# A change to a kernel

A Trainium2 kernel in raw Bass. Each change is traced through the code before it is run; then its result is given, and at the end why.

## The inputs

From the reference program:

~~~python
kernel_name = 'mk_metaformer_d2_conv_nchw256_r2_ea43e9'
~~~

The reference program's inputs, by name, type and shape:

~~~text
x: float32 [8, 128, 64, 64]
L0_conv_w1: float32 [32, 128]
L0_conv_b1: float32 [32]
L0_conv_bn_gamma: float32 [32]
L0_conv_bn_beta: float32 [32]
L0_conv_bn_mean: float32 [32]
L0_conv_bn_var: float32 [32]
L0_conv_w2: float32 [196, 32]
L0_conv_b2: float32 [196]
L0_ffn_gate_w: float32 [128, 8]
L0_ffn_gate_b: float32 [8]
L0_ffn_w1: float32 [8, 128, 512]
L0_ffn_b1: float32 [8, 512]
L0_ffn_w2: float32 [8, 512, 128]
L0_ffn_b2: float32 [8, 128]
L1_conv_weight: float32 [128, 128, 3, 3]
L1_conv_bias: float32 [128]
L1_ffn_W_gat: float32 [128, 16]
L1_ffn_att_src: float32 [4, 4]
L1_ffn_att_dst: float32 [4, 4]
L1_ffn_b_gat: float32 [16]
L1_ffn_ln_gamma: float32 [16]
L1_ffn_ln_beta: float32 [16]
L1_ffn_W1: float32 [4, 128, 256]
L1_ffn_b1: float32 [4, 256]
L1_ffn_W2: float32 [4, 256, 128]
L1_ffn_b2: float32 [4, 128]
L1_ffn_edge_index: int32 [2, 524288]
~~~

## The kernel

This version passes the check below. Parts that the changes do not touch are left out, as marked.

~~~python
from contextlib import ExitStack
import numpy as np
import concourse.bass as bass
from concourse import mybir
ALU = mybir.AluOpType
ACT = mybir.ActivationFunctionType
AX = mybir.AxisListType
F32 = mybir.dt.float32
BF16 = mybir.dt.bfloat16
I32 = mybir.dt.int32
P = 128
B, H, W = 8, 64, 64
HW = H * W
M = B * HW
TILES = HW // P
NT = 512
# ... lines 17 to 20 left out
OUT = 5
IN = OUT + KS - 1
# ... lines 23 to 30 left out
NEDGE = 16 * M
# ... lines 32 to 35 left out
COUNT1 = FE - B * COUNT0
E0, F0 = 8, 512
CAP = -(-5 * M // (4 * E0))
SLOTS = E0 * CAP
# ... lines 40 to 113 left out
class EdgeCount:
# ... lines 115 to 136 left out
    def load(self, sp, i):
        sp.dma_start(self.raw[:, 0], self.dst[:, bass.ts(i, self.C)]).then_inc(self.loaded, 16)
# ... lines 139 to 164 left out
def involution_and_routing(nc, passed, x, x1, xb, keep, edges, ln, ident, w):
    slots_all, gates_all = keep
    with ExitStack() as ctx:
        sb = lambda n, s, d: ctx.enter_context(nc.sbuf_tensor(f"a_{n}", s, d))
        sem = lambda n: ctx.enter_context(nc.semaphore(n))
        bank = [ctx.enter_context(nc.psum_tensor(f"a_bank{i}", [P, NT], F32)) for i in range(8)]
# ... lines 171 to 193 left out
        R = lambda n, d=F32: sb(n, [P, TILES, E0], d)
# ... lines 195 to 200 left out
        ln.use([bank[0][:], bank[1][:]], bank[2])
# ... lines 202 to 249 left out
        hist = EdgeCount(nc, sb, sem, dst[:, 0:B * COUNT0], counts, bank[0][:, 0:NHI], COUNT0, len(order), "cnta")
        LAG = 3
        def sums(act, i, v):
            a, (b0, b1) = v // 3, cols[v % 3]
            act.wait_ge(sum_psum, NS * i + (v + 1))
            for g in range(G):
# ... lines 256 to 259 left out
                last = nc.scalar.copy(dst, src)
# ... lines 261 to 263 left out
        def _(sp):
# ... lines 265 to 275 left out
            with sp.Fori(0, B) as i:
# ... lines 277 to 279 left out
                sp.dma_start(x1[i], xs[:]).then_inc(x1_stored, 16)
                sp.wait_ge(ln.centred, 2 * LT * i + 2 * LT)
                sp.wait_ge(x1_stored, 16 * i + 16)
                sp.sem_inc(passed, 1)
            sp.dma_start(x1[B], xs[:]).then_inc(x1_stored, 16)
            sp.wait_ge(x1_stored, 16 * (B + 1))
        @block.gpsimd
        def _(pool):
            pool.sem_inc(ht_free, 1)
            nc.gpsimd.memset(xp[:], 0.0).then_inc(setup, 1)
            ln.constants(pool)
# ... lines 291 to 301 left out
            with pool.Fori(0, B) as i:
                pool.wait_ge(ln.normed, 2 * LT * i + LT)
                for a in range(PR):
                    if a >= 2:
                        pool.wait_ge(patch_psum, NX4 * i + (PR * (a - 1) - 1) // 4 + 1)
                    pool.sem_inc(passed, 1)
                    rows = xp[:, OUT * a:OUT * a + IN]
                    nc.gpsimd.tensor_copy(
                        xq[a % 2].rearrange("p (b r c) -> p b r c", r=IN, c=IN),
                        bass.AP(tensor=rows.tensor, offset=rows.offset,
                                ap=[list(rows.ap[0]), [OUT, PR], [PI, IN], [1, IN]])).then_inc(patch_rows, 1)
# ... lines 313 to 315 left out
                pool.sem_inc(passed, 1)
                for t in range(TILES):
                    nc.gpsimd.indirect_dma_start(
                        xb, bass.IndirectOffsetOnAxis(ap=sidx[:, t:t + 1], axis=0), ht[:, t], None,
# ... lines 320 to 323 left out
        def _(pe):
            pe.wait_ge(setup, 7)
            pe.wait_ge(ln.made, 5)
            pe.wait_ge(setup_v, 5)
            pe.wait_ge(consts, 96)
            with pe.Fori(0, B) as i:
                pe.wait_ge(loaded, 16 * i + 16)
                ln.tensor(pe, xs, 2 * i)
                for t in range(LT):
                    pe.wait_ge(ln.normed, 2 * LT * i + (t + 1))
# ... lines 334 to 350 left out
                def transposed(u):
# ... lines 352 to 355 left out
                    for z in range(4 * u, min(4 * u + 4, NP)):
                        a, b = z // PR, z % PR
                        mm = nc.tensor.transpose(bank[4 + u % 2][0:KIN, (z % 4) * P:(z % 4 + 1) * P],
                                                 xq[a % 2][:, b * KIN:(b + 1) * KIN], ident[:])
# ... lines 360 to 396 left out
                ln.tensor(pe, xs, 2 * i + 1)
                pe.wait_ge(ln.normed, 2 * LT * i + 2 * LT)
                for t in range(LT):
                    if t >= 4:
                        pe.wait_ge(tok_act, LT * i + (t - 3))
                    for k in range(4):
                        mm = nc.tensor.transpose(bank[t % 4][:, k * P:(k + 1) * P],
                                                 xc[:, t * NT + k * P:t * NT + (k + 1) * P], ident[:])
# ... lines 405 to 415 left out
        def _(act):
# ... lines 417 to 420 left out
            with act.Fori(0, B) as i:
                act.wait_ge(loaded, 16 * i + 16)
                ln.scalar(act, xc, eps6, 2 * i)
# ... lines 424 to 446 left out
                ln.scalar(act, xc, eps5, 2 * i + 1)
# ... lines 448 to 454 left out
        def _(dve):
# ... lines 456 to 479 left out
            with dve.Fori(0, B) as i:
                hist.begin(dve, i)
                dve.wait_ge(loaded, 16 * i + 16)
                ln.vector(dve, xs, xc, lambda t: xp[:, 3 + 8 * t:11 + 8 * t, 3:3 + W], 2 * i)
# ... lines 484 to 493 left out
                def link(ins):
                    n[0] += 1
                    ins.then_inc(chain, 1)
                    dve.wait_ge(chain, K * i + n[0])
# ... lines 498 to 513 left out
                ln.vector(dve, xs, xc, lambda t: xc[:, t * NT:(t + 1) * NT].rearrange("p (r w) -> p r w", w=W),
# ... lines 515 to 548 left out
                nc.vector.tensor_copy(slots_all[:, bass.ts(i, TILES)], sg[:])
                nc.vector.tensor_tensor(gates_all[:, bass.ts(i, TILES)], prb[:], kept[:], ALU.mult)
# ... lines 551 to 556 left out
def experts(nc, passed, xb, yb, v, edges, ident, w):
# ... lines 558 to 560 left out
    with ExitStack() as ctx:
        sb = lambda n, s, d=F32: ctx.enter_context(nc.sbuf_tensor(f"b_{n}", s, d))
        sem = lambda n: ctx.enter_context(nc.semaphore(f"b_{n}"))
        bank = [ctx.enter_context(nc.psum_tensor(f"b_bank{i}", [P, NT], F32)) for i in range(8)]
# ... lines 565 to 575 left out
        hist = EdgeCount(nc, sb, sem, dst[:, B * COUNT0:], counts, bank[7][:, 0:NHI], COUNT1 // turns, TURN, "cntb",
# ... lines 577 to 589 left out
        yn = yb.rearrange("(n p k) d -> n p k d", p=P, k=4)
# ... lines 591 to 595 left out
        def _(sp):
# ... lines 597 to 600 left out
            with sp.Fori(0, E0 // 2) as i:
# ... lines 602 to 613 left out
                sp.sem_inc(passed, 1)
# ... lines 615 to 620 left out
        def _(pe):
            with pe.Fori(0, E0 // 2) as i:
                def turn(t):
# ... lines 624 to 626 left out
                    for k in range(4):
                        mm = nc.tensor.transpose(bank[t % 2][:, k * P:(k + 1) * P], tok[:, t % 4, k], ident[:])
# ... lines 629 to 662 left out
        def _(act):
            with act.Fori(0, E0 // 2) as i:
# ... lines 665 to 679 left out
                                             bias=b1[:, t // STEPS, f:f + 1]).then_inc(up_ready, 1)
                    if t >= 1:
                        store(act, i, t - 1)
                store(act, i, TURN - 1)
                for s in range(2):
                    act.wait_ge(y_stored[s], 16 * (TURN // 2) * i + 16 * (TURN // 2))
                    act.sem_inc(passed, 1)
        @block.vector
        def _(dve):
            hist.first(dve)
            with dve.Fori(0, E0 // 2) as i:
                hist.begin(dve, i)
                for t in range(TURN):
                    hist.make(dve, i, t)
                    if t % STEPS == 0:
                        dve.wait_ge(wload[t // STEPS], 64 * i + 64)
                    dve.wait_ge(down_psum, TURN * i + (t + 1))
                    if t >= 2:
                        dve.wait_ge(y_stored[t % 2], 16 * (TURN // 2) * i + 16 * (t // 2))
                    nc.vector.tensor_tensor(y[:, t % 2], bank[5 + t % 2][:].rearrange("p (k d) -> p k d", d=P),
                                            b2[:, t // STEPS].unsqueeze(1).broadcast_to([P, 4, P]),
                                            ALU.add).then_inc(y_ready, 1)
                hist.end(dve, i)
                for s in range(2):
                    dve.wait_ge(y_stored[s], 16 * (TURN // 2) * i + 16 * (TURN // 2))
NTL = M // P
K3 = 3
PC = W + K3 - 1
# ... lines 708 to 714 stand in the diff
        sem = lambda n: ctx.enter_context(nc.semaphore(f"c_{n}"))
        bank = [ctx.enter_context(nc.psum_tensor(f"c_bank{i}", [P, NT], F32)) for i in range(8)]
        xs = sb("xs", [P, HW])
        xc = sb("xc", [P, HW])
        xp = sb("xp", [P, PC, PC])
        yt = sb("yt", [P, TILES, P])
        yg = sb("yg", [P, TILES, P])
        yc = sb("yc", [P, TILES, P])
        mask = sb("mask", [P, TILES, P], I32)
        rl = sb("rl", [P, 2, NT])
        w9 = sb("w9", [P, K3 * K3, P])
        bias = sb("bias", [P, 1])
        wg = sb("wg", [P, HF + 2 * NH])
        att = sb("att", [P, 2, HF])
        prod = sb("prod", [P, 2, HF])
        zero = sb("zero", [P, 1])
        tr = sb("tr", [P, TILES, ROW])
        td = sb("td", [P, TILES, NH])
        sidx = sb("sidx", [P, TILES], I32)
        gate = sb("gate", [P, TILES])
        eps6 = sb("eps6", [P, 1])
        eps5 = sb("eps5", [P, 1])
        ln.use([bank[0][:], bank[1][:]], bank[2])
        RUN = 2 * B
        fidx = sb("fidx", [P, TILES], I32)
        spread = sem("spread")
        td_free = sem("td_free")
        consts, setup, setup_v = sem("consts"), sem("setup"), sem("setup_v")
        loaded = sem("loaded")
        slots_copied = sem("slots_copied")
        gathered = sem("gathered")
        clean = sem("clean")
        y_psum = sem("y_psum")
        x2_ready = sem("x2_ready")
        conv_psum = sem("conv_psum")
        conv_act = sem("conv_act")
# ... lines 751 to 756 stand in the diff
        NSTORE = 3
        block = ctx.enter_context(nc.Block())
        hn_d = hn.rearrange("(i t) p n -> i p t n", t=LT)
        rows_d = rows.rearrange("(i t p) c -> i p t c", p=P, t=TILES)
        adst_d = adst.rearrange("(i t p) c -> i p t c", p=P, t=TILES)
        @block.sync
        def _(sp):
            for dst, src in ((w9[:], w["conv"]), (bias[:], w["conv_b"]), (wg[:, 0:HF], w["gat"]),
                             (att[:, 0], w["att_src"].broadcast_to([P, HF])),
                             (att[:, 1], w["att_dst"].broadcast_to([P, HF]))):
                sp.dma_start(dst, src).then_inc(consts, 16)
            sp.dma_start(xs[:], x1[0]).then_inc(loaded, 16)
            with sp.Fori(0, B) as i:
                sp.wait_ge(x3_ready, LT * i + LT)
                sp.sem_inc(passed, 1)
                sp.dma_start(x3[i], xs[:]).then_inc(x3_stored, 16)
                sp.wait_ge(ln.centred, LT * RUN + 2 * LT * i + 2 * LT)
                sp.sem_inc(passed, 1)
                sp.wait_ge(x3_stored, 16 * i + 16)
                sp.sem_inc(passed, 1)
                sp.dma_start(xs[:], x1[i + 1]).then_inc(loaded, 16)
                sp.wait_ge(ln.normed, LT * RUN + 2 * LT * i + 2 * LT)
                sp.sem_inc(passed, 1)
                sp.dma_start(hn_d[i], xc[:].rearrange("p (t n) -> p t n", n=NT)).then_inc(stored, 16)
                sp.wait_ge(table_ready, 5 * i + 5)
                sp.sem_inc(passed, 1)
                sp.dma_start(rows_d[i], tr[:]).then_inc(stored, 16)
                sp.dma_start(adst_d[i], td[:]).then_inc(stored, 16)
                sp.wait_ge(stored, 16 * NSTORE * i + 16 * NSTORE)
                sp.sem_inc(buffers_free, 1)
            sp.wait_ge(loaded, 16 * (B + 1))
        @block.gpsimd
        def _(pool):
            for t, value in ((xp, 0.0), (eps6, 1e-6), (eps5, 1e-5), (zero, 0.0)):
                nc.gpsimd.memset(t[:], value).then_inc(setup, 1)
            def gather():
                for t in range(TILES):
                    nc.gpsimd.indirect_dma_start(yt[:, t], None, yb,
                                                 bass.IndirectOffsetOnAxis(ap=sidx[:, t:t + 1], axis=0)
# ... lines 796 to 800 left out
            with pool.Fori(0, B) as i:
                pool.wait_ge(clean, 7 * i + 2)
                pool.wait_ge(slots_copied, i + 2)
                pool.sem_inc(passed, 1)
                gather()
                pool.wait_ge(table_ready, 5 * i + 5)
                pool.sem_inc(passed, 1)
                for t in range(TILES):
                    nc.gpsimd.indirect_dma_start(v, bass.IndirectOffsetOnAxis(ap=fidx[:, t:t + 1], axis=0),
                                                 td[:, t], None, bounds_check=NEDGE - 1, oob_is_err=False
# ... lines 811 to 813 left out
            pool.wait_ge(gathered, 16 * TILES * (B + 1))
        @block.tensor
        def _(pe):
            pe.wait_ge(setup, 4)
            pe.wait_ge(consts, 80)
            pe.wait_ge(setup_v, 5)
            with pe.Fori(0, B) as i:
                pe.wait_ge(clean, 7 * i + 7)
                for t in range(LT):
                    if t >= 4:
                        pe.wait_ge(x2_ready, LT * i + (t - 3))
                    for k in range(4):
                        mm = nc.tensor.transpose(bank[t % 4][:, k * P:(k + 1) * P], yc[:, 4 * t + k], ident[:])
                    mm.then_inc(y_psum, 1)
                pe.wait_ge(x2_ready, LT * i + LT)
                ln.tensor(pe, xs, RUN + 2 * i)
                for t in range(LT):
                    pe.wait_ge(ln.normed, LT * RUN + 2 * LT * i + min(t + 2, LT))
                    if t >= 2:
                        pe.wait_ge(conv_act, LT * i + (t - 1))
                    for k in range(K3 * K3):
                        a, b = k // K3, k % K3
                        mm = nc.tensor.matmul(bank[4 + t % 2][:], w9[:, k], xp[:, 8 * t + a:8 * t + a + 8, b:b + W],
                                              start=(k == 0), stop=(k == K3 * K3 - 1))
                    mm.then_inc(conv_psum, 1)
                pe.wait_ge(x3_ready, LT * i + LT)
                ln.tensor(pe, xs, RUN + 2 * i + 1)
                pe.wait_ge(ln.normed, LT * RUN + 2 * LT * i + 2 * LT)
                C = HF + 2 * NH
                for q in range(2):
                    for t in range(TILES // 2):
                        z = q * TILES // 2 + t
                        mm = nc.tensor.matmul(bank[6 + q][:, t * C:(t + 1) * C], xc[:, z * P:(z + 1) * P], wg[:],
# ... lines 847 to 852 stand in the diff
            act.wait_ge(consts, 80)
            with act.Fori(0, B) as i:
                ln.scalar(act, xc, eps6, RUN + 2 * i)
                for t in range(LT):
                    act.wait_ge(conv_psum, LT * i + (t + 1))
                    if t >= 2:
                        act.wait_ge(x3_ready, LT * i + (t - 1))
# ... lines 860 to 865 stand in the diff
                nc.vector.tensor_copy(sidx[:], slots_all[:, bass.ts(j + 1, TILES)]).then_inc(slots_copied, 1)
                nc.vector.tensor_copy(gate[:], gates_all[:, bass.ts(j, TILES)]).then_inc(clean, 1)
            elif k == 1:
                dve.wait_ge(clean, 7 * j + 1)
                nc.vector.tensor_tensor(yg[:], yt[:], gate[:].unsqueeze(2).broadcast_to([P, TILES, P]),
                                        ALU.mult).then_inc(clean, 1)
            elif k == 2:
                dve.wait_ge(clean, 7 * j + 2)
                nc.vector.tensor_scalar(yc[:], yg[:], 1e4, -1e4, ALU.min, ALU.max).then_inc(clean, 1)
                nc.vector.tensor_scalar(mask[:], yg[:], 0.0, 0.0, ALU.mult, ALU.is_equal).then_inc(clean, 1)
            elif k == 3:
                dve.wait_ge(clean, 7 * j + 4)
                dve.sem_inc(passed, 1)
                nc.vector.copy_predicated(yc[:], mask[:], yg[:]).then_inc(clean, 1)
            elif k == 4:
                dve.wait_ge(clean, 7 * j + 5)
                nc.vector.tensor_tensor(mask[:], yg[:], yg[:], ALU.not_equal).then_inc(clean, 1)
            elif k == 5:
                dve.wait_ge(clean, 7 * j + 6)
                dve.sem_inc(passed, 1)
                nc.vector.copy_predicated(yc[:].rearrange("p a b -> p (a b)"), mask[:].rearrange("p a b -> p (a b)"),
                                          zero[:].broadcast_to([P, TILES * P])).then_inc(clean, 1)
        @block.vector
        def _(dve):
            dve.wait_ge(setup, 4)
            nc.vector.memset(gates_all[:, NTL:], 0.0)
            nc.vector.memset(slots_all[:, NTL:], 0).then_inc(setup_v, 1)
            dve.wait_ge(consts, 80)
            for k in range(2):
                nc.vector.tensor_tensor(prod[:, k], wg[:, 0:HF], att[:, k], ALU.mult).then_inc(setup_v, 1)
            dve.wait_ge(setup_v, 3)
            for k in range(2):
                nc.vector.tensor_reduce(wg[:, HF + NH * k:HF + NH * (k + 1)],
# ... lines 899 to 903 left out
            with dve.Fori(0, B) as i:
# ... lines 905 to 910 left out
                ln.vector(dve, xs, xc, lambda t: xp[:, 1 + 8 * t:9 + 8 * t, 1:1 + W], RUN + 2 * i)
# ... lines 912 to 916 left out
                ln.vector(dve, xs, xc, lambda t: xc[:, t * NT:(t + 1) * NT].rearrange("p (r w) -> p r w", w=W),
                          RUN + 2 * i + 1)
                dve.wait_ge(td_free, i + 1)
                nc.vector.tensor_copy(fidx[:], first_i[:, bass.ts(i, TILES)]).then_inc(table_ready, 1)
                for q in range(2):
                    dve.wait_ge(table_psum, 2 * i + (q + 1))
                    src = bank[6 + q][:, 0:TILES // 2 * (HF + 2 * NH)].rearrange("p (t c) -> p t c", c=HF + 2 * NH)
                    h = slice(q * TILES // 2, (q + 1) * TILES // 2)
                    nc.vector.tensor_copy(tr[:, h], src[:, :, 0:ROW]).then_inc(table_ready, 1)
                    nc.vector.tensor_copy(td[:, h], src[:, :, ROW:]).then_inc(table_ready, 1)
N = M
LF = FE.bit_length() - 1
RES = HF + 2 * NH
BIG = 1e30
def sort_edges(nc, src, dst, srcs, dsts, cont, ident):
    with ExitStack() as ctx:
        sb = lambda n, s, d=F32: ctx.enter_context(nc.sbuf_tensor(f"s_{n}", s, d))
        sem = lambda n: ctx.enter_context(nc.semaphore(f"s_{n}"))
        bank = [ctx.enter_context(nc.psum_tensor(f"s_bank{i}", [P, NT], F32)) for i in range(8)]
# ... lines 936 to 943 left out
        for k in range(1, LF + LP + 1):
            if k >= LF:
                steps.append(("sign", k, 0))
            if k > LF:
                steps.append(("turn", 0, 0))
                steps += [("rows", k, j - LF) for j in range(k - 1, LF - 1, -1)]
                steps.append(("turn", 1, 0))
            steps += [("both" if k < LF else "rows", k, j) for j in range(min(k, LF) - 1, -1, -1)]
# ... lines 952 to 980 left out
        def _(pe):
            for t, (back, a) in enumerate(turns):
                pe.wait_ge(turn_in, t + 1)
                for q in range(NTURN):
                    if t:
                        pe.wait_ge((turn_act, turn_dve)[q % 2], (NTURN // 2) * (t - 1) + q // 2 + 1)
                    for z in range(4):
# ... lines 988 to 990 left out
                        mm = nc.tensor.transpose(bank[q][:, z * P:(z + 1) * P], blk, ident[:])
                    mm.then_inc(turn_psum, 1)
        @block.scalar
        def _(act):
            for t in range(len(turns)):
                for q in range(0, NTURN, 2):
                    act.wait_ge(turn_psum, NTURN * t + q + 1)
                    nc.scalar.copy(bank_dst(t, q), bank[q][:].rearrange("p (b q) -> p b q", b=4)
                                   ).then_inc(turn_act, 1)
        @block.vector
        def _(dve):
# ... lines 1002 to 1017 left out
            for kind, k, j in steps:
# ... lines 1019 to 1037 left out
                elif kind == "rows":
# ... lines 1039 to 1063 left out
def node_ranges(nc, counts, ends, endtab, ident):
    last_i, first_i, has = ends
    with ExitStack() as ctx:
        sb = lambda n, s, d=F32: ctx.enter_context(nc.sbuf_tensor(f"h_{n}", s, d))
        sem = lambda n: ctx.enter_context(nc.semaphore(f"h_{n}"))
        ps = [ctx.enter_context(nc.psum_tensor(f"h_ps{i}", [P, NT], F32)) for i in range(2)]
        cum, tot = sb("cum", [P, NTL]), sb("tot", [P, NTL])
        endc, tmp = sb("endc", [P, NTL]), sb("tmp", [P, NTL])
# ... lines 1072 to 1090 left out
        def _(pe):
            pe.wait_ge(made, 3)
            nc.tensor.matmul(ps[0][:, 0:NTL], lower[:], counts[:], start=True, stop=True)
            nc.tensor.matmul(ps[0][:, NTL:2 * NTL], ones[:], counts[:], start=True, stop=True).then_inc(sums, 1)
            pe.wait_ge(chain, 4)
            for q in range(2):
                mm = nc.tensor.transpose(ps[1][:, q * P:(q + 1) * P], endc[:, q * P:(q + 1) * P], ident[:])
            mm.then_inc(sums, 1)
        @block.vector
        def _(dve):
            n = [0]
            def link(ins):
                n[0] += 1
                ins.then_inc(chain, 1)
                dve.wait_ge(chain, n[0])
            dve.wait_ge(sums, 1)
            link(nc.vector.tensor_copy(tot[:], ps[0][:, NTL:2 * NTL]))
            link(nc.vector.tensor_tensor_scan(cum[:], tot[:], tot[:], 0.0, ALU.add, ALU.bypass))
            link(nc.vector.tensor_tensor(cum[:], cum[:], tot[:], ALU.subtract))
            link(nc.vector.tensor_tensor(endc[:], cum[:], ps[0][:, 0:NTL], ALU.add))
            link(nc.vector.tensor_scalar(has[:], counts[:], 1.0, None, ALU.min))
            link(nc.vector.tensor_scalar(tmp[:], endc[:], -1.0, 0.0, ALU.add, ALU.max))
            link(nc.vector.tensor_copy(last_i[:, 0:NTL], tmp[:]))
            link(nc.vector.tensor_tensor(cum[:], endc[:], counts[:], ALU.subtract))
            link(nc.vector.tensor_scalar(tmp[:], has[:], -2.0 * NEDGE, 2.0 * NEDGE, ALU.mult, ALU.add))
            link(nc.vector.tensor_tensor(cum[:], cum[:], tmp[:], ALU.add))
            link(nc.vector.tensor_copy(first_i[:], cum[:]))
# ... lines 1118 to 1121 left out
def partition_starts(nc, adst, dsts, v):
    with ExitStack() as ctx:
        d0 = ctx.enter_context(nc.sbuf_tensor("v_d0", [P, 1], I32))
        a0 = ctx.enter_context(nc.sbuf_tensor("v_a0", [P, NH], F32))
# ... lines 1126 to 1134 left out
        def _(pool):
            pool.wait_ge(loaded, 16)
            nc.gpsimd.indirect_dma_start(a0[:], None, adst, bass.IndirectOffsetOnAxis(ap=d0[:], axis=0)
                                         ).then_inc(got, 16)
COMP = HF + NH
class Chain:
    def __init__(self, eng, sem, base=0):
        self.eng, self.sem, self.base, self.n = eng, sem, base, 0
# ... lines 1143 to 1149 left out
def edge_states(nc, passed, rows, srcs, cont, v, res, hn, ys, w):
# ... lines 1151 to 1153 left out
    with ExitStack() as ctx:
        sb = lambda n, s, d=F32: ctx.enter_context(nc.sbuf_tensor(f"e_{n}", s, d))
        sem = lambda n: ctx.enter_context(nc.semaphore(f"e_{n}"))
# ... lines 1157 to 1159 left out
        vd = sb("vd", [P, 2, U, NH])
        row = sb("row", [P, 2, U, ROW])
        neg = sb("neg", [P, U])
        dst = sb("dst", [P, 1 + U, NH])
        mx = sb("mx", [P, 1 + U, NH])
        score = sb("score", [P, U, NH])
        lrel = sb("lrel", [P, U, NH])
        dx = sb("dx", [P, 2, U, NH])
        ex = sb("ex", [P, 2, U, NH])
        msg = sb("msg", [P, U, NH, NE])
# ... lines 1170 to 1177 left out
        bank = [ctx.enter_context(nc.psum_tensor(f"e_bank{i}", [P, NT], F32)) for i in range(8)]
# ... lines 1179 to 1193 left out
        res_c = res.rearrange("(p n u) c -> n p u c", p=P, u=U)
        block = ctx.enter_context(nc.Block())
        @block.sync
        def _(sp):
# ... lines 1198 to 1206 left out
            for s in range(2):
                sp.dma_start(h[:, s], hn[s]).then_inc(h_loaded[s], 16)
            with sp.Fori(0, TURNS - 1) as i:
                for s in range(2):
                    flags(i, s)
                for s in range(2):
                    sp.wait_ge(up_psum, NF1 * TURN * i + NF1 * STEP * (s + 1))
                    sp.sem_inc(passed, 1)
                    sp.dma_start(h[:, s], hn[2 * i + 2 + s]).then_inc(h_loaded[s], 16)
# ... lines 1216 to 1244 left out
        def _(act):
# ... lines 1246 to 1249 left out
            with act.Fori(0, TURNS) as i:
# ... lines 1251 to 1257 left out
                for s in range(2):
# ... lines 1259 to 1268 left out
                    act.dma_start(ys[2 * i + s], y[:, s]).then_inc(y_stored[s], 16)
# ... lines 1270 to 1277 left out
        def _(pool):
            pool.sem_inc(rows_free, 2)
            with pool.Fori(0, TURNS) as i:
                for s in range(2):
                    pool.wait_ge(rows_free, 2 * i + s + 1)
                    pool.wait_ge(idx_ready, 2 * i + s + 1)
                    pool.sem_inc(passed, 1)
                    for u in range(U):
                        nc.gpsimd.indirect_dma_start(row[:, s, u], None, rows,
                                                     bass.IndirectOffsetOnAxis(ap=idx[:, s, u:u + 1], axis=0)
# ... lines 1288 to 1291 left out
        def _(dve):
# ... lines 1293 to 1302 left out
            with dve.Fori(0, TURNS) as i:
                for s in range(2):
# ... lines 1305 to 1310 left out
                    for h in range(NH):
# ... lines 1312 to 1316 left out
                    nc.vector.tensor_copy(idx[:, s], allidx[:, bass.ds((2 * i + s + 2) * U, U)]
                                          ).then_inc(idx_ready, 1)
                    link(nc.vector.tensor_tensor(score[:], row[:, s, :, HF:], dst[:, 1:], ALU.add))
                    link(nc.vector.scalar_tensor_tensor(out=lrel[:], in0=score[:], scalar=0.2, in1=score[:],
                                                        op0=ALU.mult, op1=ALU.max))
                    for h in range(NH):
# ... lines 1323 to 1325 left out
                    link(nc.vector.tensor_tensor(dx[:, 0], mx[:, 0:U], neg[:].unsqueeze(2).broadcast_to([P, U, NH]),
# ... lines 1327 to 1332 left out
                    link(nc.vector.tensor_tensor(msg[:], row[:, s, :, 0:HF].rearrange("p u (h e) -> p u h e", e=NE),
                                                 ex[:, 1].unsqueeze(3).broadcast_to([P, U, NH, NE]), ALU.mult))
                    dve.sem_inc(rows_free, 1)
                    for c in range(COMP):
                        h = c // NE if c < HF else c - HF
                        add = msg[:, :, c // NE, c % NE] if c < HF else ex[:, 1, :, h]
# ... lines 1339 to 1345 left out
def join_partitions(nc, res, dsts, endtab, ident):
    with ExitStack() as ctx:
        sb = lambda n, s, d=F32: ctx.enter_context(nc.sbuf_tensor(f"j_{n}", s, d))
        sem = lambda n: ctx.enter_context(nc.semaphore(f"j_{n}"))
        ps = ctx.enter_context(nc.psum_tensor("j_ps", [P, NT], F32))
        pb = ctx.enter_context(nc.psum_tensor("j_pb", [P, NT], F32))
        ends = sb("ends", [P, RES])
# ... lines 1353 to 1357 left out
        x3 = sb("x3", [P, 3, COMP])
# ... lines 1359 to 1373 left out
        def _(sp):
            slow = dict(allow_slow_non_contiguous=True)
            sp.dma_start(ends[:], res.rearrange("(p f) c -> p f c", p=P)[:, FE - 1]).then_inc(loaded, 16)
# ... lines 1377 to 1381 left out
        def _(pool):
# ... lines 1383 to 1385 left out
            nc.gpsimd.indirect_dma_start(place[:], None, endtab, bass.IndirectOffsetOnAxis(ap=gi[:, 0:1], axis=0)
                                         ).then_inc(got, 16)
            pool.wait_ge(asked, 2)
            nc.gpsimd.indirect_dma_start(rr[:], None, res, bass.IndirectOffsetOnAxis(ap=gi[:, 0:1], axis=0)
                                         ).then_inc(got, 16)
            pool.wait_ge(asked, 3)
            nc.gpsimd.indirect_dma_start(res, bass.IndirectOffsetOnAxis(ap=gi[:, 1:2], axis=0), new[:], None,
# ... lines 1393 to 1395 left out
        def _(pe):
            pe.wait_ge(made, 2)
            pe.wait_ge(exps, 1)
            for k in range(3):
                mm = nc.tensor.transpose(ps[0:COMP, k * P:(k + 1) * P], x3[:, k], ident[:])
            mm.then_inc(turned, 1)
            pe.wait_ge(exps, 3)
            nc.tensor.transpose(pb[:, 0:COMP], xc[:, 0:P], ident[0:COMP, 0:COMP])
            nc.tensor.transpose(pb[:, COMP:2 * COMP], mc[:, 0:P], ident[0:COMP, 0:COMP]).then_inc(turned, 1)
# ... lines 1405 to 1411 left out
        def _(dve):
# ... lines 1413 to 1418 left out
            nc.vector.tensor_copy(x3[:, 0], ends[:, 0:COMP])
            nc.vector.tensor_copy(by_head(x3[:, 1, 0:HF]), ends[:, COMP:].unsqueeze(2).broadcast_to([P, NH, NE]))
            nc.vector.tensor_copy(x3[:, 1, HF:], ends[:, COMP:])
            nc.vector.tensor_copy(x3[:, 2], df[:, 0:1].broadcast_to([P, COMP])).then_inc(exps, 1)
# ... lines 1423 to 1431 left out
            link(nc.vector.tensor_tensor(dx[:, 0], dx[:, 0], mc[:, 1:], ALU.subtract))
            nc.vector.tensor_tensor(dx[:, 1], t3[:, 1], mc[:, 1:], ALU.subtract).then_inc(exps, 1)
            dve.wait_ge(exped, 1)
            link(nc.vector.tensor_tensor(dx[:, 1], dx[:, 1], t3[:, 0], ALU.mult))
            nc.vector.tensor_tensor_scan(xc[:, 1:], dx[:, 0], dx[:, 1], 0.0, ALU.mult, ALU.add).then_inc(exps, 1)
            dve.wait_ge(got, 16)
            link(nc.vector.tensor_copy(pf[:, 0:1], place[:]))
            link(nc.vector.tensor_copy(pf[:, 1:2], first[:]))
            link(nc.vector.tensor_scalar(pf[:, 0:1], pf[:, 0:1], -1.0, None, ALU.add))
            nc.vector.tensor_copy(gi[:, 0:1], pf[:, 0:1]).then_inc(asked, 1)
            link(nc.vector.tensor_tensor(pf[:, 1:2], pf[:, 0:1], pf[:, 1:2], ALU.subtract))
            link(nc.vector.tensor_scalar(pf[:, 1:2], pf[:, 1:2], float(FE), None, ALU.is_lt))
            link(nc.vector.tensor_tensor(pf[:, 2:3], df[:, 1:2], df[:, 2:3], ALU.is_equal))
            link(nc.vector.tensor_tensor(pf[:, 1:2], pf[:, 1:2], pf[:, 2:3], ALU.mult))
            link(nc.vector.tensor_scalar(pf[:, 1:2], pf[:, 1:2], -2.0 * NEDGE, 2.0 * NEDGE, ALU.mult, ALU.add))
            link(nc.vector.tensor_tensor(pf[:, 0:1], pf[:, 0:1], pf[:, 1:2], ALU.add))
            nc.vector.tensor_copy(gi[:, 1:2], pf[:, 0:1])
            dve.wait_ge(turned, 2)
            link(nc.vector.tensor_copy(fr[:], pb[:, 0:2 * COMP].rearrange("p (k c) -> p k c", k=2)))
            dve.wait_ge(got, 32)
            nc.vector.tensor_copy(by_head(d2[:, 0, 0:HF]), rr[:, COMP:].unsqueeze(2).broadcast_to([P, NH, NE]))
            link(nc.vector.tensor_copy(d2[:, 0, HF:], rr[:, COMP:]))
            link(nc.vector.tensor_tensor(mn[:], d2[:, 0], fr[:, 1], ALU.max))
            link(nc.vector.tensor_tensor(d2[:, 0], d2[:, 0], mn[:], ALU.subtract))
            nc.vector.tensor_tensor(d2[:, 1], fr[:, 1], mn[:], ALU.subtract).then_inc(exps, 1)
            dve.wait_ge(exped, 2)
            link(nc.vector.tensor_tensor(new[:, 0:COMP], rr[:, 0:COMP], d2[:, 0], ALU.mult))
            link(nc.vector.tensor_tensor(d2[:, 1], d2[:, 1], fr[:, 0], ALU.mult))
# ... lines 1460 to 1466 stand in the diff
    GT = max(GROUPS) * TILES
    with ExitStack() as ctx:
        sb = lambda n, s, d=F32: ctx.enter_context(nc.sbuf_tensor(f"f_{n}", s, d))
        sem = lambda n: ctx.enter_context(nc.semaphore(f"f_{n}"))
        wide = [ctx.enter_context(nc.psum_tensor(f"f_wide{i}", [P, 2, NT], F32)) for i in range(2)]
        bank = [ctx.enter_context(nc.psum_tensor(f"f_bank{i}", [P, NT], F32)) for i in range(2)]
        xo = sb("xo", [P, 2, HW])
        ye = sb("ye", [P, RING, NE, NT])
        prod = sb("prod", [P, 2, NE, NT])
        acc = sb("acc", [P, 2, 2, NT])
        gt = sb("gt", [P, 2, K1, P])
        pick = sb("pick", [P, LT, NE])
# ... lines 1479 to 1486 stand in the diff
        es_, mh_, mn_, d0_, d1_, den_ = (F4(n) for n in ("es", "mh", "mn", "d0", "d1", "den"))
        agg_ = sb("agg", [P, GT, HF])
# ... lines 1489 to 1495 stand in the diff
        gates_ready, gates_psum, gates_turned = sem("gates_ready"), sem("gates_psum"), sem("gates_turned")
        spread, scaled = sem("spread"), sem("scaled")
        halved, summed = sem("halved"), sem("summed")
        out_ready = sem("out_ready")
        stored = [sem(f"stored{s}") for s in range(2)]
        STEPS = B * LT
        first = [sum(GROUPS[:k]) for k in range(len(GROUPS))]
        group_of = [k for k, size in enumerate(GROUPS) for _ in range(size)]
# ... lines 1504 to 1511 stand in the diff
                if r >= RING:
                    sp.wait_ge(scaled, 2 * (r - RING + 1))
                sp.dma_start(ye[:, r % RING], ys[r]).then_inc(y_loaded[r % RING], 16)
        @block.gpsimd
        def _(pool):
            nc.gpsimd.iota(e4[:], pattern=[[1, NE]], base=-NE, channel_multiplier=0,
                           allow_small_or_imprecise_dtypes=True).then_inc(made, 1)
            for n in range(B):
                if n >= AHEAD:
                    pool.wait_ge(out_ready, LT * (n - AHEAD + 1))
                for t in range(n * TILES, (n + 1) * TILES):
                    nc.gpsimd.indirect_dma_start(st[:, t], None, res,
                                                 bass.IndirectOffsetOnAxis(ap=last_i[:, t:t + 1], axis=0)
                                                 ).then_inc(got[group_of[n]], 16)
            for k, size in enumerate(GROUPS):
                pool.wait_ge(got[k], 16 * TILES * size)
        @block.tensor
        def _(pe):
            def gates(n):
                pe.wait_ge(gates_ready, group_of[n] + 1)
                if n >= 2:
                    pe.wait_ge(gates_turned, n - 1)
                nc.tensor.transpose(bank[n % 2][:, 0:P], g[:, n * TILES:(n + 1) * TILES].rearrange(
                    "p t e -> p (t e)"), ident[:]).then_inc(gates_psum, 1)
            def share(r):
                n, t = divmod(r, LT)
                if t == 0:
# ... lines 1539 to 1547 left out
            for r in range(STEPS):
                n, t = divmod(r, LT)
                if t == 0:
                    gates(n)
                share(r)
        @block.scalar
        def _(act):
            def load(n):
                act.dma_start(xo[:, n % 2], x3[n]).then_inc(x_loaded[n % 2], 16)
            def gates(k):
# ... lines 1558 to 1576 left out
            for n in range(B):
                if n in first:
                    gates(group_of[n])
                    turned(n)
                if n and n + 1 < B:
                    act.wait_ge(stored[(n - 1) % 2], 16 * ((n - 1) // 2 + 1))
                    load(n + 1)
                if n + 1 < B and n + 1 not in first:
# ... lines 1585 to 1587 left out
            for s in range(2):
                act.wait_ge(stored[s], 16 * (B // 2))
        @block.vector
        def _(dve):
            tt, ts = nc.vector.tensor_tensor, nc.vector.tensor_scalar
            heads = lambda a: a.rearrange("p t (h e) -> p t h e", e=NE)
            link = Chain(dve, chain)
            def scale(r, h):
                dve.wait_ge(spread, 2 * r + h + 1)
                if h == 0:
                    dve.wait_ge(y_loaded[r % RING], 16 * (r // RING + 1))
                    if r >= 2:
                        dve.wait_ge(halved, r - 1)
                tt(prod[:, r % 2, 2 * h:2 * h + 2], ye[:, r % RING, 2 * h:2 * h + 2], wide[h][:],
                   ALU.mult).then_inc(scaled, 1)
            def halve(r):
                dve.wait_ge(scaled, 2 * r + 2)
                if r >= 2:
                    dve.wait_ge(out_ready, r - 1)
                tt(acc[:, r % 2], prod[:, r % 2, 0:2], prod[:, r % 2, 2:4], ALU.add).then_inc(halved, 1)
            def whole(r):
                dve.wait_ge(halved, r + 1)
                tt(acc[:, r % 2, 0], acc[:, r % 2, 0], acc[:, r % 2, 1], ALU.add).then_inc(summed, 1)
            def out(r):
                n, t = divmod(r, LT)
                dve.wait_ge(summed, r + 1)
                if t == 0:
                    dve.wait_ge(x_loaded[n % 2], 16 * (n // 2 + 1))
                c = slice(t * NT, (t + 1) * NT)
                tt(xo[:, n % 2, c], xo[:, n % 2, c], acc[:, r % 2, 0], ALU.add).then_inc(out_ready, 1)
            def node_gates(k):
                T = GROUPS[k] * TILES
                c = slice(first[k] * TILES, (first[k] + GROUPS[k]) * TILES)
                es, mh, mn, d0, d1, den, agg, tmp, hb, mean, var, m1, m2, i1 = (
                    a[:, 0:T] for a in (es_, mh_, mn_, d0_, d1_, den_, agg_, tmp_, hb_, mean_, var_, m1_, m2_, i1_))
                A4, A16 = [P, T, NH], [P, T, HF]
                per_node = lambda a, s=A4: a.unsqueeze(2).broadcast_to(s)
# ... lines 1625 to 1631 stand in the diff
                link(tt(mh, st[:, c, COMP:], per_node(hs), ALU.mult))
                link(tt(mh, mh, per_node(hb), ALU.add))
                link(tt(mn, mh, es, ALU.max))
                link(tt(d0, mh, mn, ALU.subtract))
                tt(d1, es, mn, ALU.subtract).then_inc(asks, 1)
                dve.wait_ge(exped, 3 * k + 1)
                link(tt(den, st[:, c, HF:COMP], d0, ALU.mult))
                link(tt(den, den, d1, ALU.add))
# ... lines 1640 to 1646 stand in the diff
                link(nc.vector.tensor_reduce(mean, agg, AX.X, ALU.add))
                link(ts(mean, mean, 1.0 / HF, None, ALU.mult))
                link(tt(agg, agg, per_node(mean, A16), ALU.subtract))
                link(tt(tmp, agg, agg, ALU.mult))
                link(nc.vector.tensor_reduce(var, tmp, AX.X, ALU.add))
                ts(var, var, 1.0 / HF, 1e-5, ALU.mult, ALU.add).then_inc(asks, 1)
                dve.wait_ge(exped, 3 * k + 2)
                link(nc.vector.reciprocal(var, var))
                link(tt(agg, agg, per_node(var, A16), ALU.mult))
                link(tt(agg, agg, by_feature(1), ALU.mult))
                link(tt(agg, agg, by_feature(2), ALU.add))
                link(nc.vector.tensor_reduce(es, agg.rearrange("p t (h e) -> p t e h", e=NE), AX.X, ALU.add))
                link(ts(es, es, 1.0 / NH, None, ALU.mult))
                be = e4[:].unsqueeze(1).broadcast_to(A4)
                def top(scores, best, hot):
                    link(nc.vector.tensor_reduce(best, scores, AX.X, ALU.max))
                    link(tt(hot, scores, per_node(best), ALU.is_equal))
                    link(tt(hot, hot, be, ALU.mult))
                    link(nc.vector.tensor_reduce(i1, hot, AX.X, ALU.min))
                    link(tt(hot, be, per_node(i1), ALU.is_equal))
                top(es, m1, d0)
                link(nc.vector.scalar_tensor_tensor(out=mh, in0=d0, scalar=-BIG, in1=es, op0=ALU.mult, op1=ALU.add))
                top(mh, m2, d1)
                tt(m2, m2, m1, ALU.subtract).then_inc(asks, 1)
                dve.wait_ge(exped, 3 * k + 3)
                link(ts(m1, m2, 1.0, None, ALU.add))
                link(nc.vector.reciprocal(m1, m1))
                link(tt(m2, m2, m1, ALU.mult))
                link(tt(d0, d0, per_node(m1), ALU.mult))
                link(tt(d1, d1, per_node(m2), ALU.mult))
                tt(g[:, c], d0, d1, ALU.add).then_inc(gates_ready, 1)
            dve.wait_ge(made, 1)
            nc.vector.tensor_reduce(pick[:], ident[:].rearrange("p (r k e) -> p r e k", r=LT, e=NE), AX.X,
# ... lines 1680 to 1686 stand in the diff
                begin, end = first[k] * LT, (first[k] + size) * LT
                for r in range(begin, end + 1):
                    if r < end:
                        scale(r, 0)
                    if r > begin:
                        whole(r - 1)
                    if r < end:
                        scale(r, 1)
                    if r > begin:
                        out(r - 1)
                    if r < end:
                        halve(r)
def metaformer(nc, x, y, w):
    scratch = lambda n, s, d=F32: nc.dram_tensor(n, s, d, kind="Internal").ap()
    x1, x3 = scratch("x1_dram", (B + 1, P, HW)), scratch("x3_dram", (B, P, HW))
    hn = scratch("hn_dram", (B * LT, P, NT))
    ys = scratch("ys_dram", (B * LT, P, NE, NT))
    xb, yb = scratch("xb_dram", (SLOTS, P)), scratch("yb_dram", (SLOTS, P))
    rows, adst = scratch("rows_dram", (M, ROW)), scratch("adst_dram", (M, NH))
    srcs, dsts = scratch("srcs_dram", (P, FE), I32), scratch("dsts_dram", (P, FE), I32)
    cont = scratch("cont_dram", (P, FE))
    endtab = scratch("endtab_dram", (N, 1), I32)
    v = scratch("v_dram", (NEDGE, NH))
    res = scratch("res_dram", (NEDGE, RES))
    with ExitStack() as ctx:
        keep = lambda n, s, d: ctx.enter_context(nc.sbuf_tensor(f"keep_{n}", s, d))
        ln = LayerNorm(nc, keep, lambda n: ctx.enter_context(nc.semaphore(n)), "ln")
        made = ctx.enter_context(nc.semaphore("ident_made"))
        ident = keep("ident", [P, P], F32)
        with nc.Block() as block:
            @block.gpsimd
            def _(pool):
                nc.gpsimd.memset(ident[:], 0.0).then_inc(made, 1)
                pool.wait_ge(made, 1)
                nc.gpsimd.affine_select(out=ident[:], in_=ident[:], compare_op=ALU.not_equal, fill=1.0, base=0,
                                        pattern=[[-1, P]], channel_multiplier=1).then_inc(made, 1)
                pool.wait_ge(made, 2)
        slots = keep("slots", [P, NTL + 2 * TILES], I32)
        gates0 = keep("gates0", [P, NTL + TILES], F32)
        counts = keep("counts", [P, NTL], F32)
        passed = ctx.enter_context(nc.semaphore("passed"))
        sort_sems = sort_edges(nc, w["src"], w["dst"], srcs, dsts, cont, ident)
        with nc.Block() as block:
            @block.sync
            def _(sp):
                for handle in sort_sems:
                    sp.sem_clear(handle)
        involution_and_routing(nc, passed, x, x1, xb, (slots, gates0), (w["dst"], counts), ln, ident, w["involution"])
        experts(nc, passed, xb, yb, v, (w["dst"], counts), ident, w["experts"])
# ... lines 1736 to 1747 stand in the diff
    a = {n: np.asarray(v) for n, v in inputs.items()}
    l0, l1, f0, f1 = (lambda n, k=k: a[k + n] for k in ("L0_conv_", "L1_conv_", "L0_ffn_", "L1_ffn_"))
    row = lambda v: v.reshape(1, -1)
    weights = {
        "involution": {"w1t": l0("w1").T, "w2t": l0("w2").T, "b2": row(l0("b2")),
                       "bn": np.stack([l0(n) for n in ("b1", "bn_gamma", "bn_beta", "bn_mean", "bn_var")], axis=1),
                       "gate_w": f0("gate_w"), "gate_b": row(f0("gate_b"))},
        "experts": {"w1": f0("w1"), "w2": f0("w2"), "b1": f0("b1").reshape(E0, F0 // P, P).transpose(0, 2, 1),
                    "b2": f0("b2").reshape(E0, 1, P)},
        "conv": {"conv": l1("weight").transpose(1, 2, 3, 0).reshape(P, K3 * K3, P),
                 "conv_b": l1("bias").reshape(P, 1), "gat": f1("W_gat"),
                 "att_src": row(f1("att_src")), "att_dst": row(f1("att_dst"))},
        "gates": {n: row(f1(n)) for n in ("b_gat", "ln_gamma", "ln_beta")},
        "gelu": {"w1": f1("W1"), "w2": f1("W2"), "b1": f1("b1").reshape(NE, 2, P).transpose(2, 0, 1),
                 "b2": f1("b2").T},
    }
    nc = bacc.Bacc("TRN2", target_bir_lowering=False, num_devices=1)
    arrays = {}
    def put(name, v):
        arrays[name] = np.ascontiguousarray(v)
        return nc.dram_tensor(name, arrays[name].shape, mybir.dt.from_np(arrays[name].dtype),
                              kind="ExternalInput").ap()
    w = {stage: {n: put(f"in_{stage}_{n}", v) for n, v in group.items()} for stage, group in weights.items()}
    edges = f1("edge_index").astype(np.int32)
    w["src"], w["dst"] = put("in_src", edges[0].reshape(P, FE)), put("in_dst", edges[1].reshape(P, FE))
    x = put("in_x", a["x"].reshape(B, P, HW))
    y = nc.dram_tensor("out_y", (B, P, HW), F32, kind="ExternalOutput").ap()
    metaformer(nc, x, y, w)
    r = run_bass_kernel_spmd(nc, [arrays], core_ids=[0])
    return r.results[0]["out_y"].reshape(B, P, H, W)
~~~

## The check

Each version is built for the chip and then run in the instruction-level simulator with its race detector on. The run must end, and the outputs must be finite and agree with the reference within bounds. A version can fail by a data race, a semaphore race, a deadlock, NaN or inf, wrong values, a read of memory that it has not written, or a refusal by the build. The simulator fills memory that was never written with NaN and refuses most reads of bytes that still belong to an earlier tile. The race detector takes semaphore waits and drains, with what follows from them, as order. Queue order serves between TensorE's matmuls and transposes, except in the row-tile case below; on another engine it does not order a compute instruction's write after an earlier compute instruction's read, whatever the distance. It also counts as data races, when nothing orders them, two engines on one PSUM bank and 32-partition quadrant, reads included; two matmuls from different row tiles of one tiling mode into one bank and quadrant; and two Pool instructions in which different Q7 cores both read or both write the same 16 partitions, the cores being counted from each operand's start partition. A wait on an engine's compute instruction covers its earlier compute instructions. Most reads of SBUF or PSUM bytes last written under another tensor's name are refused, padding included.

## Change 1, to the kernel above

~~~diff
--- before.py
+++ after.py
@@ -708,7 +708,7 @@
 NH, NE = 4, 4
 HF = NH * NE
 ROW = HF + NH
-def combine_and_conv(nc, passed, x1, yb, x3, hn, rows, adst, v, first_i, keep, ln, ident, w):
+def combine_and_conv(nc, passed, x1, yb, x3, hn, rows, adst, v, first_i, keep, tables, ln, ident, w):
     slots_all, gates_all = keep
     with ExitStack() as ctx:
         sb = lambda n, s, d=F32: ctx.enter_context(nc.sbuf_tensor(f"c_{n}", s, d))
@@ -751,6 +751,7 @@
         x3_ready = sem("x3_ready")
         table_psum = sem("table_psum")
         table_ready = sem("table_ready")
+        table_kept = sem("table_kept")
         x3_stored = sem("x3_stored")
         stored = sem("stored")
         buffers_free = sem("buffers_free")
@@ -847,6 +848,7 @@
                                               start=True, stop=True)
                     mm.then_inc(table_psum, 1)
                 pe.wait_ge(table_ready, 5 * i + 5)
+                pe.wait_ge(table_kept, 2 * i + 2)
         @block.scalar
         def _(act):
             act.wait_ge(setup, 4)
@@ -860,6 +862,11 @@
                     nc.scalar.activation(rl[:, t % 2], bank[4 + t % 2][:], ACT.Relu,
                                          bias=bias[:]).then_inc(conv_act, 1)
                 ln.scalar(act, xc, eps5, RUN + 2 * i + 1)
+                for q in range(2):
+                    act.wait_ge(table_ready, 5 * i + 2 * q + 3)
+                    nc.scalar.copy(tables[:, bass.ds(i * TILES + q * (TILES // 2), TILES // 2)],
+                                   bank[6 + q][:, 0:TILES // 2 * (HF + 2 * NH)].rearrange(
+                                       "p (t c) -> p t c", c=HF + 2 * NH)).then_inc(table_kept, 1)
         def clean_step(dve, j, k):
             if k == 0:
                 dve.wait_ge(gathered, 16 * TILES * j + 16 * TILES)
@@ -1460,7 +1467,7 @@
             link(nc.vector.tensor_tensor(new[:, 0:COMP], new[:, 0:COMP], d2[:, 1], ALU.add))
             nc.vector.tensor_copy(new[:, COMP:], mn[:, HF:COMP]).then_inc(asked, 1)
 GROUPS = (1, 2, 2, 2, 1)
-def gates_and_output(nc, passed, x3, ys, y, res, rows, adst, ends, ident, w):
+def gates_and_output(nc, passed, x3, ys, y, res, tables, ends, ident, w):
     last_i, _, has = ends
     RING = 6
     AHEAD = 3
@@ -1479,8 +1486,6 @@
         part = sb("part", [P, K1])
         g = sb("g", [P, B * TILES, NE])
         st = sb("st", [P, B * TILES, RES])
-        tr = sb("tr", [P, B * TILES, ROW])
-        td = sb("td", [P, B * TILES, NH])
         par = sb("par", [P, 3, HF])
         e4 = sb("e4", [P, NE])
         F4 = lambda n: sb(n, [P, GT, NH])
@@ -1489,7 +1494,6 @@
         tmp_ = sb("tmp", [P, GT, HF])
         hb_, mean_, var_, m1_, m2_, i1_ = (sb(n, [P, GT]) for n in ("hb", "mean", "var", "m1", "m2", "i1"))
         made, consts, chain, asks, exped = (sem(n) for n in ("made", "consts", "chain", "asks", "exped"))
-        t_loaded = sem("tables_loaded")
         got = [sem(f"got{k}") for k in range(len(GROUPS))]
         x_loaded = [sem(f"image_loaded{s}") for s in range(2)]
         y_loaded = [sem(f"experts_loaded{s}") for s in range(RING)]
@@ -1504,8 +1508,6 @@
         block = ctx.enter_context(nc.Block())
         @block.sync
         def _(sp):
-            sp.dma_start(tr[:], rows.rearrange("(t p) c -> p t c", p=P)).then_inc(t_loaded, 16)
-            sp.dma_start(td[:], adst.rearrange("(t p) c -> p t c", p=P)).then_inc(t_loaded, 16)
             for k, n in enumerate(("b_gat", "ln_gamma", "ln_beta")):
                 sp.dma_start(par[:, k], w[n].broadcast_to([P, HF])).then_inc(consts, 16)
             for r in range(STEPS):
@@ -1625,7 +1627,7 @@
                 bh = lambda a: a.unsqueeze(3).broadcast_to([P, T, NH, NE])
                 by_feature = lambda j: par[:, j].unsqueeze(1).broadcast_to(A16)
                 hs = has[:, c]
-                link(tt(es, tr[:, c, HF:], td[:, c], ALU.add))
+                link(tt(es, tables[:, c, HF:ROW], tables[:, c, ROW:], ALU.add))
                 link(nc.vector.scalar_tensor_tensor(out=es, in0=es, scalar=0.2, in1=es, op0=ALU.mult, op1=ALU.max))
                 link(ts(hb, hs, BIG, -BIG, ALU.mult, ALU.add))
                 dve.wait_ge(got[k], 16 * T)
@@ -1640,7 +1642,7 @@
                 link(ts(den, den, 1e-16, None, ALU.add))
                 link(nc.vector.reciprocal(den, den))
                 link(tt(heads(agg), heads(st[:, c, 0:HF]), bh(d0), ALU.mult))
-                link(tt(heads(tmp), heads(tr[:, c, 0:HF]), bh(d1), ALU.mult))
+                link(tt(heads(tmp), heads(tables[:, c, 0:HF]), bh(d1), ALU.mult))
                 link(tt(agg, agg, tmp, ALU.add))
                 link(tt(heads(agg), heads(agg), bh(den), ALU.mult))
                 link(tt(agg, agg, by_feature(0), ALU.add))
@@ -1680,7 +1682,6 @@
                                     ALU.add).then_inc(made, 1)
             nc.vector.tensor_reduce(part[:], ident[:].rearrange("p (r k e) -> p k r e", r=LT, e=NE), AX.XY,
                                     ALU.add).then_inc(made, 1)
-            dve.wait_ge(t_loaded, 32)
             dve.wait_ge(consts, 48)
             for k, size in enumerate(GROUPS):
                 node_gates(k)
@@ -1736,12 +1737,13 @@
         last_i, first_i = keep("last_i", [P, NTL + 2 * TILES], I32), keep("first_i", [P, NTL], I32)
         has = keep("has", [P, NTL], F32)
         node_ranges(nc, counts, (last_i, first_i, has), endtab, ident)
-        combine_and_conv(nc, passed, x1, yb, x3, hn, rows, adst, v, first_i, (slots, gates0), ln, ident,
+        tables = keep("tables", [P, NTL, HF + 2 * NH], F32)
+        combine_and_conv(nc, passed, x1, yb, x3, hn, rows, adst, v, first_i, (slots, gates0), tables, ln, ident,
                          w["conv"])
         partition_starts(nc, adst, dsts, v)
         edge_states(nc, passed, rows, srcs, cont, v, res, hn, ys, w["gelu"])
         join_partitions(nc, res, dsts, endtab, ident)
-        gates_and_output(nc, passed, x3, ys, y, res, rows, adst, (last_i, first_i, has), ident, w["gates"])
+        gates_and_output(nc, passed, x3, ys, y, res, tables, (last_i, first_i, has), ident, w["gates"])
 def kernel(**inputs):
     import concourse.bacc as bacc
     from concourse.bass_utils import run_bass_kernel_spmd
~~~

### Trace

1. The diff, hunk by hunk.
- Signature of `combine_and_conv`: gains `tables`.
- New semaphore `table_kept`.
- TensorE, end of each trip: adds `pe.wait_ge(table_kept, 2 * i + 2)`.
- ScalarE, end of each trip: two copies from `bank[6 + q]` into `tables`, each behind a `table_ready` wait, each incrementing `table_kept`.
- `gates_and_output`: `rows`, `adst` replaced by `tables`.
- The SBUF tensors `tr`, `td` of that function and the semaphore `t_loaded` are removed, with the two loads and `dve.wait_ge(t_loaded, 32)`.
- `node_gates` reads `tables[:, c, HF:ROW]`, `tables[:, c, ROW:]`, `tables[:, c, 0:HF]`.
- `metaformer`: `tables = keep("tables", [P, NTL, HF + 2 * NH], F32)`, allocated after `node_ranges`.

2. Constants. HW = 4096, TILES = 32, M = 32768, NTL = 256, HF = 16, NH = 4, ROW = 20, C = 24. LT is not printed; the transposes index `yc[:, 4 * t + k]` over 32 tiles, so LT = 8. `tables` is 256 × 24 × 4 = 24,576 bytes per partition and stays allocated to the end of `metaformer`.

3. Two engines on banks 6 and 7. Is ScalarE's read ordered after VectorE's reads of the same bank? VectorE increments `table_ready` five times a trip: `fidx` (5i+1), `tr` and `td` of q = 0 (5i+2, 5i+3), `tr` and `td` of q = 1 (5i+4, 5i+5). ScalarE does `act.wait_ge(table_ready, 5 * i + 2 * q + 3)`.
- i = 0: q = 0 needs 3, q = 1 needs 5.
- i = 4: 23 and 25.
- i = 7: 38 and 40, the last value reached.
For q = 0 both VectorE reads of bank 6 are complete, and what VectorE may still read is bank 7, another bank. For q = 1 both reads of bank 7 are complete. The Trainium skill, in "PSUM — Partial Sum Buffer", counts a read against a read in one bank and quadrant as a collision; these waits keep each pair apart. Only VectorE increments `table_ready` in the printed lines, so each value has a single source.

4. TensorE write before the ScalarE read. VectorE's copies of half q stand behind `dve.wait_ge(table_psum, 2 * i + (q + 1))`, and `table_psum` is attached to the last matmul of that half. ScalarE's wait follows from those copies, so bank 6+q is complete when ScalarE reads it. While ScalarE reads bank 6, TensorE may still write bank 7, which is a different bank.

5. Next trip's write over the banks. Can the matmuls of trip i+1 overwrite bank 6 or 7 while ScalarE still reads them? `pe.wait_ge(table_kept, 2 * i + 2)` needs 2 at i = 0, 10 at i = 4 and 16 at i = 7; ScalarE gives two increments a trip, attached to the copies. TensorE issues nothing of trip i+1 before both are complete. VectorE's reads in trip i+1 follow `table_psum` 2i+3, which follows that wait, so they too come after ScalarE's reads. `ln.use([bank[0][:], bank[1][:]], bank[2])` keeps the layer norm off banks 6 and 7, and the convolution uses 4 and 5.

6. Deadlock. ScalarE now stops at the end of trip i until `table_ready` is 5i+5. What does that value need?
- `table_psum`, from matmuls behind `ln.normed` at LT·RUN + 2·LT·i + 2·LT, which needs `ln.scalar(act, xc, eps5, RUN + 2 * i + 1)`. That call precedes the new waits on ScalarE.
- `dve.wait_ge(td_free, i + 1)`. Its increment is in left-out GpSimd lines; the scatter there reads `td` after `table_ready` of the earlier trip and the printed GpSimd loop waits on no ScalarE semaphore.
TensorE already waited for `table_ready` 5i+5 at the end of trip i, and ScalarE's work of trip i+1 normalises statistics that TensorE produces in trip i+1. The added stop therefore holds back nothing that could have run earlier. `table_kept` 2i+2 needs only `table_ready` 5i+5 and ScalarE arriving there. No cycle forms. The body of `LayerNorm` is left out.

7. Indices and operands of the copy. The destination `bass.ds(i * TILES + q * (TILES // 2), TILES // 2)` covers tiles 0–15 and 16–31 at i = 0, 128–159 at i = 4, and 224–255 at i = 7, so all 256 tiles are written once and none lies outside. The source is columns 0 to 383 of the bank, viewed as [128, 16, 24]; the matmuls write `t * C:(t + 1) * C` for t = 0..15, the same 384 columns. Shapes match, both are fp32, and ScalarE reads PSUM and writes SBUF. The destination offset comes from the loop register, in multiples of 4 bytes; the Trainium skill, in "SBUF — State Buffer", says a register-held start address is not checked, and this one is element-aligned. Whether ScalarE has a register left for it cannot be counted from the printed lines. Its neighbours on ScalarE, `ln.scalar` before and after, name `xc` and the eps tiles, not `tables`.

8. Values. Before the change, `rows_d[i]` with `"(i t p) c -> i p t c"` put `tr[p, t]` at row (32i + t)·128 + p, and the reload `"(t p) c -> p t c"` returned it at tile 32i + t. ScalarE writes half q, tile t at 32i + 16q + t, the same position. Old `tr` held columns 0:20 and `td` columns 20:24. So `tr[:, c, HF:]` is `tables[:, c, HF:ROW]`, `td[:, c]` is `tables[:, c, ROW:]`, and `tr[:, c, 0:HF]` is `tables[:, c, 0:HF]`. Both inputs of the changed `tt` start at partition 0. The numbers are identical fp32 copies.

9. Removed wait. `dve.wait_ge(t_loaded, 32)` covered only the two removed loads; `dve.wait_ge(consts, 48)` still guards `par`. The reads of `tables` lie four blocks after the writes. The last write is awaited by TensorE at `table_kept` 16 inside its own block, and from there the order rests on block boundaries, which already carry `has`, `first_i` and `last_i` across blocks. The boundary's code is not printed. `rows` and `adst` are still stored for `edge_states` and `partition_starts`.

10. Space. `tables` is allocated after the first two stages, so they are unaffected. In `combine_and_conv`: `xs`, `xc`, `yt`, `yg`, `yc`, `mask` 6 × 16,384 = 98,304; `xp` 66 × 66 × 4 = 17,424; `rl` 4,096; `w9` 4,608; `tr`, `td` 3,072; small tiles under 1,000. Sum about 128,500. Printed kept tensors: `ident` 512, `slots` 1,280, `gates0` 1,152, `counts` 1,024, `last_i` 1,280, `first_i` and `has` 2,048, about 7,300. With `tables` the total is about 160,400 against roughly 212,992 usable, leaving some 51 KiB for the unprinted layer-norm tiles. In `gates_and_output`, 20,480 + 4,096 bytes go and 24,576 come, no net change, and it fitted with the layer-norm tiles before. In `edge_states` the tensors `h`, `y`, `allidx`, the weights and U are left out, so that total cannot be formed. Semaphores: one added, one removed.

11. Weighing. The printed lines show no race, no cycle, no unwritten read and no change of value. The riskiest new access is ScalarE's read of `bank[6 + q]`, closed on one side by `act.wait_ge(table_ready, 5 * i + 2 * q + 3)` and on the other by `pe.wait_ge(table_kept, 2 * i + 2)`. The remaining risk is a build refusal, from 24 KiB more held through `edge_states` or from the register-based destination on ScalarE. The version is expected to pass.

Verdict before the run: it passes the check (chance of passing: 80 in 100).

### Result

The version passed the check. It also gave the right result on a Trainium2 chip.

## Why change 1 passed

A near version failed with a data race:

~~~text
PsumBankConflict: PSUM bank conflict (core 0): Activation READ(c_bank6) and the earlier DVE READ(c_bank6) both use PSUM bank 6, partitions 0-31, and nothing orders them: the earlier instruction is DVE instruction #9820 and engine Activation is only synchronized with DVE instructions through #9817.
Prior Instruction I-13724 : DVE TensorCopy out=[dt.float32@c_td_set:[[128, 128], [1, 64]]] in=[dt.float32@c_bank6_set+20:[[512, 128], [24, 16], [1, 4]]]  update:S[c_table_ready]++1
Current Instruction I-13440 : ACT TensorCopy out=[dt.float32@keep_tables_set:R[Activation_tmp_13447][[6144, 128], [1, 384]]] in=[dt.float32@c_bank6_set:[[512, 128], [1, 384]]]  update:S[c_table_kept]++1
~~~

From that version to this one:

~~~diff
--- before.py
+++ after.py
@@ -864,5 +864,5 @@
                 ln.scalar(act, xc, eps5, RUN + 2 * i + 1)
                 for q in range(2):
-                    act.wait_ge(table_psum, 2 * i + (q + 1))
+                    act.wait_ge(table_ready, 5 * i + 2 * q + 3)
                     nc.scalar.copy(tables[:, bass.ds(i * TILES + q * (TILES // 2), TILES // 2)],
                                    bank[6 + q][:, 0:TILES // 2 * (HF + 2 * NH)].rearrange(
~~~

The change adds a second reader of banks 6 and 7: ScalarE copies each bank into `tables`, while VectorE already copies it into `tr` and `td`. The deciding rule is in the Trainium skill, "PSUM — Partial Sum Buffer": two engines on one bank and 32-partition quadrant collide, reads included. The message applies the same rule.

The line that keeps it right is `act.wait_ge(table_ready, 5 * i + 2 * q + 3)`. VectorE increments `table_ready` five times a trip: `fidx`, then `tr` and `td` per half. So 5i+3 follows both reads of bank 6 and 5i+5 both reads of bank 7. TensorE's order before ScalarE follows through VectorE's `dve.wait_ge(table_psum, 2 * i + (q + 1))`.

The near version waited on `table_psum` instead. That orders ScalarE after the matmuls, but it releases both readers together. The message names the pair: I-13724, VectorE's copy from `c_bank6_set+20` into `c_td_set`, and I-13440, ScalarE's copy of `c_bank6_set` into `keep_tables_set`. By the skill page such readers on trn2 raise `PSUM_COLLISION` and mostly get wrong data; a chip run of the near version is not run.

`pe.wait_ge(table_kept, 2 * i + 2)` keeps the next trip's matmuls off both banks until ScalarE's copies complete; a version without it is not run.

The trace in hindsight. Step 3 decided it: it counted the five `table_ready` increments and matched 5i+3 and 5i+5 to banks 6 and 7.

Step 10's "small tiles under 1,000" holds: `att` and `prod` take 128 bytes each, `sidx`, `gate` and `fidx` 128 each, `wg` 96, and four scalars 16, so 752; the listed terms then sum to about 128,300, within its 128,500. Its "after the first two stages" undercounts: `sort_edges`, `involution_and_routing`, `experts` and `node_ranges` all precede the allocation of `tables`, and none of them is affected. This does not change the outcome.

Steps 2, 6, 9 and 10 rested on left-out lines: `LT`, `td_free`, the `LayerNorm` body, block boundaries, the tensors of `edge_states`. The pass settles the doubts about space, ScalarE's register and cross-block order.

To carry over. When a change adds a second engine reading a PSUM bank that another engine already reads, check that the two reads are ordered, for instance by a wait that counts the first reader's last completed read of that bank; a wait on the matmul that releases both readers together does not order them. Check also that the next write to the bank waits for the new reader.
